# A change to a kernel

A Trainium2 kernel in raw Bass. Each change is traced through the code before it is run; then its result is given, and at the end why.

## The inputs

From the reference program:

~~~python
kernel_name = 'mk_dlrm_tower_d1_rec_r8_ab68e7'
~~~

The reference program's inputs, by name, type and shape:

~~~text
dense_ctx: float32 [2048, 16]
ids: int32 [2048, 39]
tbl_0: float32 [1000, 16]
tbl_1: float32 [125000, 16]
tbl_2: float32 [12500, 16]
tbl_3: float32 [125000, 16]
tbl_4: float32 [12500, 16]
tbl_5: float32 [12500, 16]
tbl_6: float32 [1000, 16]
tbl_7: float32 [12500, 16]
tbl_8: float32 [1250, 16]
tbl_9: float32 [125000, 16]
tbl_10: float32 [1000, 16]
tbl_11: float32 [125000, 16]
tbl_12: float32 [1250, 16]
tbl_13: float32 [1000, 16]
tbl_14: float32 [125000, 16]
tbl_15: float32 [1250, 16]
tbl_16: float32 [12500, 16]
tbl_17: float32 [1000, 16]
tbl_18: float32 [125000, 16]
tbl_19: float32 [1250, 16]
tbl_20: float32 [12500, 16]
tbl_21: float32 [125000, 16]
tbl_22: float32 [12500, 16]
tbl_23: float32 [125000, 16]
tbl_24: float32 [1000, 16]
tbl_25: float32 [1000, 16]
tbl_26: float32 [1250, 16]
tbl_27: float32 [125000, 16]
tbl_28: float32 [1000, 16]
tbl_29: float32 [12500, 16]
tbl_30: float32 [125000, 16]
tbl_31: float32 [125000, 16]
tbl_32: float32 [125000, 16]
tbl_33: float32 [125000, 16]
tbl_34: float32 [12500, 16]
tbl_35: float32 [12500, 16]
tbl_36: float32 [12500, 16]
tbl_37: float32 [12500, 16]
tbl_38: float32 [1250, 16]
W_top1: float32 [272, 512]
b_top1: float32 [512]
W_top2: float32 [512, 256]
b_top2: float32 [256]
W_top3: float32 [256, 1]
L0_rec_W0: float32 [128, 1521, 1]
L0_rec_W1: float32 [128, 4992, 1]
~~~

## The kernel

This version passes the check below.

~~~python
import concourse.bass as bass
from concourse import mybir
from contextlib import ExitStack
B, F, D = 2048, 39, 16
H = 128
P = 128
F1 = F + 1
PARTS = 3
SH = 3
R = SH * F
NSHIFT = (F + 1) // 2
J = -(-NSHIFT // SH)
TILES = B // P
NB = 512
BPT = P * D // NB
CB = 2 * BPT
GB = 2 * P
GROUPS = B // GB
BB = NB // D
C4 = NB // P
HALF = P // 2
HB = HALF // D
NPAIR = 8
SPLIT = (0, 2, 4, 6)
NS = len(SPLIT)
NPART = 4
NSEL = 4
STEPS = J + 1
AHEAD = 5
M1, M2 = 4, 2
MLP_AT = {1: 0, 3: 1, 4: 2, 5: 3}
def t_parity(c):
    return (c // BPT + 1) % 2
def part_buffer(c, j):
    return (NS * c + SPLIT.index(j)) % NPART
def part_before(j):
    back, r = divmod(SPLIT.index(j) - NPART, NS)
    return back, SPLIT[r]
def rows_of(j):
    return min(SH, NSHIFT - SH * j) * F
def build(nc, ids, tables, w0a, w0b, w1t, wt1, wt1d, wt2, wt3, b1, b2, dense_t, consts, out):
    f32, f32r, bf16, i32 = mybir.dt.float32, mybir.dt.float32r, mybir.dt.bfloat16, mybir.dt.int32
    ALU, ACT = mybir.AluOpType, mybir.ActivationFunctionType
    with ExitStack() as ctx:
        def sb(name, shape, dt=f32):
            return ctx.enter_context(nc.sbuf_tensor(name, shape, dt))
        def pb(name, shape, dt=f32):
            return ctx.enter_context(nc.psum_tensor(name, shape, dt))
        def sem(name):
            return ctx.enter_context(nc.semaphore(name))
        idx = sb("idx", [P, 2, F], i32)
        rows = sb("rows", [P, 2, F, D])
        rest = sb("rest", [P, D, F])
        parts = sb("parts", [P, D, PARTS, F], bf16)
        xT = sb("xT", [R, 2, P, D], bf16)
        a_sb = sb("a_sb", [R, 2, NB])
        pairs = sb("pairs", [R, NPAIR, NB])
        pairs_hi = sb("pairs_hi", [R, NPART, NB], f32r)
        pairs_lo = sb("pairs_lo", [R, NPART, NB], f32r)
        h_sb = sb("h_sb", [H, NB])
        hT = sb("hT", [P, C4, H])
        xd = sb("xd", [P, 2, C4, HB, F1])
        g_sb = sb("g_sb", [H, F1, GB])
        w0x = sb("w0x", [R, 2, J, H])
        w0 = sb("w0", [R, J, H])
        w0_hi = sb("w0_hi", [R, J, H], f32r)
        w0_lo = sb("w0_lo", [R, J, H], f32r)
        w1 = sb("w1", [H, F, H])
        wt1_sb = sb("wt1_sb", [P, 2, M1 * P])
        wt1d_sb = sb("wt1d_sb", [D, M1 * P])
        wt2_sb = sb("wt2_sb", [P, M1, M2 * P])
        wt3_sb = sb("wt3_sb", [P, M2])
        b1_sb = sb("b1_sb", [P, M1])
        b2_sb = sb("b2_sb", [P, M2])
        dn = sb("dn", [D, GB])
        z = sb("z", [H, 2, GB])
        u1 = sb("u1", [P, M1, GB])
        u2 = sb("u2", [P, M2, GB])
        y = sb("y", [1, GB])
        NSELC = STEPS * R
        OX, OI, OM = NSELC, NSELC + F, NSELC + F + P
        cst = sb("cst", [P, OM + HB * F1])
        cb = sb("cb", [P, OI + P], bf16)
        select = cb[0:R, 0:NSELC].rearrange("k (u m) -> k u m", u=STEPS)
        unpart = cb[0:R, OX:OX + F]
        ident16 = cb[:, OI:OI + P]
        ident = cst[:, OI:OI + P]
        own = cst[:, OM:OM + HB * F1].rearrange("p (b f) -> p b f", b=HB)
        psel = pb("psel", [P, NSEL, NB])
        ph = pb("ph", [H, NB])
        pg = pb("pg", [H, 2, NB])
        pm = pb("pm", [P, NB])
        pm16 = pm[0:R, :].bitcast(bf16).rearrange("r (d b) -> r d b", b=P)
        s_ids = [sem("s_ids0"), sem("s_ids1")]
        s_gather = [sem("s_gather0"), sem("s_gather1")]
        s_const, s_w0, s_w1, s_mlpw = sem("s_const"), sem("s_w0"), sem("s_w1"), sem("s_mlpw")
        s_setup = sem("s_setup")
        s_split = sem("s_split")
        s_tr, s_xT = sem("s_tr"), sem("s_xT")
        s_sel, s_a = sem("s_sel"), sem("s_a")
        s_pairs, s_main = sem("s_pairs"), sem("s_main")
        s_hi, s_lo = sem("s_hi"), sem("s_lo")
        s_h, s_hTp, s_hT = sem("s_h"), sem("s_hTp"), sem("s_hT")
        s_xp, s_xd = sem("s_xp"), sem("s_xd")
        s_g, s_ga = sem("s_g"), sem("s_ga")
        s_z2, s_z1c, s_z2c = sem("s_z2"), sem("s_z1c"), sem("s_z2c")
        s_mlp, s_act = sem("s_mlp"), sem("s_act")
        s_dn, s_out = sem("s_dn"), sem("s_out")
        block = ctx.enter_context(nc.Block())
        @block.sync
        def _(sp):
            def load_ids(t, p):
                sp.dma_start(idx[:, p, :], ids[t, :, :]).then_inc(s_ids[p], 16)
            load_ids(0, 0)
            load_ids(1, 1)
            sp.dma_start(cst[:, :], consts[:, :]).then_inc(s_const, 16)
            sp.dma_start(w0x[:, 0, :, :], w0a[:, :, :]).then_inc(s_w0, 16)
            sp.dma_start(w0x[:, 1, :, :], w0b[:, :, :]).then_inc(s_w0, 16)
            sp.dma_start(w1[:, :, :], w1t[:, :, :]).then_inc(s_w1, 16)
            sp.dma_start(wt1_sb[:, :, :], wt1[:, :, :]).then_inc(s_mlpw, 16)
            sp.dma_start(wt1d_sb[:, :], wt1d[:, :]).then_inc(s_mlpw, 16)
            sp.dma_start(wt2_sb[:, :, :], wt2[:, :, :]).then_inc(s_mlpw, 16)
            sp.dma_start(wt3_sb[:, :], wt3[:, :]).then_inc(s_mlpw, 16)
            sp.dma_start(b1_sb[:, :], b1[:, :]).then_inc(s_mlpw, 16)
            sp.dma_start(b2_sb[:, :], b2[:, :]).then_inc(s_mlpw, 16)
            sp.dma_start(dn[:, :], dense_t[0, :, :]).then_inc(s_dn, 16)
            with sp.Fori(1, GROUPS) as g:
                for p in range(2):
                    sp.wait_ge(s_gather[p], 16 * F * g)
                    load_ids(2 * g + p, p)
        @block.gpsimd
        def _(pool):
            def gather(g, p, again):
                pool.wait_ge(s_ids[p], 16 * g + 16)
                if again:
                    pool.wait_ge(s_split, 8 * g - 8 + 4 * p + 4)
                if again:
                    pool.wait_ge(s_ids[p], 32)
                for f in range(F):
                    pool.indirect_dma_start(rows[:, p, f, :], None, tables[f][:, :],
                                            bass.IndirectOffsetOnAxis(ap=idx[:, p, f:f + 1], axis=0)
                                            ).then_inc(s_gather[p], 16)
            gather(0, 0, False)
            gather(0, 1, False)
            with pool.Fori(1, GROUPS) as g:
                gather(g, 0, True)
                gather(g, 1, True)
        @block.tensor
        def _(pe):
            def transposes(t, p, half):
                pe.wait_ge(s_split, 4 * t + 4)
                for e in range(D // 2):
                    last = nc.tensor.transpose(pm16[:, e, :], parts[:, half * (D // 2) + e, :, :]
                                               .rearrange("b a f -> b (a f)"), ident16)
                last.then_inc(s_tr, 1)
            def selection(k, c, u):
                cols = xT[:, c // BPT, (c % BPT) * BB:(c % BPT + 1) * BB, :].rearrange("r b d -> r (b d)")
                m = rows_of(u - 1) if u else R
                nc.tensor.matmul(psel[0:m, u % NSEL, :], select[:, u, 0:m], cols,
                                 start=True, stop=True).then_inc(s_sel, 1)
            def free_bank(k, u, first):
                v = u - NSEL
                if v < 0:
                    if first:
                        return
                    v, k = v + STEPS, k - 1
                if v == 0:
                    pe.wait_ge(s_a, k + 1)
                else:
                    pe.wait_ge(s_pairs, J * k + v)
            def select_step(i, c, u, first, final):
                over, v = divmod(u, STEPS)
                kk, cc = CB * i + c + over, c + over
                if final and cc == CB:
                    return
                if v == 0 and cc % BPT == 0:
                    pe.wait_ge(s_xT, 4 * i + 2 * (cc // BPT) + 2)
                free_bank(kk, v, first and cc == 0)
                selection(kk, cc % CB, v)
            def fields(k, c):
                for g in range(C4):
                    b0 = (c % BPT) * BB + g * (P // D)
                    cols = xT[:, c // BPT, b0:b0 + P // D, :].rearrange("r b d -> r (b d)")
                    last = nc.tensor.matmul(pm[:, g * F:(g + 1) * F], cols, unpart, start=True, stop=True)
                last.then_inc(s_xp, 1)
            def transpose_h(k):
                pe.wait_ge(s_h, k + 1)
                for g in range(C4):
                    last = nc.tensor.transpose(pm[:, g * P:(g + 1) * P], h_sb[:, g * P:(g + 1) * P], ident)
                last.then_inc(s_hTp, 1)
            def contract(k, c, rnd, first):
                pe.wait_ge(s_hT, k + 1)
                pe.wait_ge(s_xd, k + 1)
                if not (first and rnd == 0):
                    pe.wait_ge(s_ga, 2 * k + rnd)
                for e in range(2):
                    g = 2 * rnd + e
                    for r in range(2):
                        s = slice(r * HALF, (r + 1) * HALF)
                        last = nc.tensor.matmul(pg[:, r, e * HB * F1:(e + 1) * HB * F1], hT[s, g, :],
                                                xd[s, c % 2, g, :, :].rearrange("p b f -> p (b f)"),
                                                start=True, stop=True)
                last.then_inc(s_g, 1)
            def cin2(g):
                pe.wait_ge(s_ga, 2 * CB * g + 2 * CB)
                for f in range(F):
                    last = nc.tensor.matmul(pm[:, 0:GB], w1[:, f, :], g_sb[:, f, :], start=f == 0, stop=f == F - 1)
                last.then_inc(s_z2, 1)
            def mlp(g, part):
                if part < 2:
                    if part == 0:
                        pe.wait_ge(s_z1c, g + 1)
                        pe.wait_ge(s_z2c, g + 1)
                        pe.wait_ge(s_dn, 16 * g + 16)
                    for e in range(2):
                        m = slice((2 * part + e) * P, (2 * part + e + 1) * P)
                        o = pm[:, e * GB:(e + 1) * GB]
                        nc.tensor.matmul(o, wt1_sb[:, 0, m], z[:, 0, :], start=True, stop=False)
                        nc.tensor.matmul(o, wt1_sb[:, 1, m], z[:, 1, :], start=False, stop=False)
                        last = nc.tensor.matmul(o, wt1d_sb[:, m], dn[:, :], start=False, stop=True)
                elif part == 2:
                    pe.wait_ge(s_act, 4 * g + 2)
                    for e in range(M2):
                        for a in range(M1):
                            last = nc.tensor.matmul(pm[:, e * GB:(e + 1) * GB], wt2_sb[:, a, e * P:(e + 1) * P],
                                                    u1[:, a, :], start=a == 0, stop=a == M1 - 1)
                else:
                    pe.wait_ge(s_act, 4 * g + 3)
                    for a in range(M2):
                        last = nc.tensor.matmul(pm[0:1, 0:GB], wt3_sb[:, a:a + 1], u2[:, a, :],
                                                start=a == 0, stop=a == M2 - 1)
                last.then_inc(s_mlp, 1)
            def group(i, first, final):
                for c in range(CB):
                    k = CB * i + c
                    k0 = first and c == 0
                    fetch = c % BPT == BPT - 2 and not (final and c == CB - 2)
                    t = 2 * i + c // BPT + 1
                    for j in range(J):
                        select_step(i, c, j + AHEAD, first, final)
                        if j in SPLIT:
                            pe.wait_ge(s_lo, NS * k + SPLIT.index(j) + 1)
                        else:
                            pe.wait_ge(s_pairs, J * k + j + 1)
                        if j == 0 and not k0:
                            pe.wait_ge(s_h, k)
                        m, start, stop = rows_of(j), j == 0, j == J - 1
                        if j in SPLIT:
                            n = part_buffer(c, j)
                            hi, lo = pairs_hi[0:m, n, :], pairs_lo[0:m, n, :]
                            nc.tensor.matmul(ph[:, :], w0_hi[0:m, j, :], hi, start=start, stop=False)
                            nc.tensor.matmul(ph[:, :], w0_lo[0:m, j, :], hi, start=False, stop=False)
                            last = nc.tensor.matmul(ph[:, :], w0_hi[0:m, j, :], lo, start=False, stop=stop)
                        else:
                            last = nc.tensor.matmul(ph[:, :], w0[0:m, j, :], pairs[0:m, (J * c + j) % NPAIR, :],
                                                    start=start, stop=stop)
                        last.then_inc(s_main, 1)
                        if j == 0 and c == 1 and not first:
                            pe.wait_ge(s_z2c, i)
                            fields(k - 1, 0)
                        if j == 1 and not k0:
                            pe.wait_ge(s_xd, k)
                            transpose_h(k - 1)
                        if j == 3 and not k0:
                            contract(k - 1, (c - 1) % CB, 0, first and c == 1)
                        if j == 5 and c == 0 and not first:
                            contract(k - 1, CB - 1, 1, False)
                        if j == 3 and fetch:
                            pe.wait_ge(s_hT, k)
                            transposes(t, t_parity(c), 0)
                        if j == 5 and fetch:
                            pe.wait_ge(s_xT, 2 * t + 1)
                            transposes(t, t_parity(c), 1)
                        if j == 5 and not first and c in MLP_AT:
                            pe.wait_ge(s_hT, k)
                            mlp(i - 1, MLP_AT[c])
                    if c == 0 and not first:
                        select_step(i, c, J + AHEAD, first, final)
                        pe.wait_ge(s_hT, k)
                        cin2(i - 1)
                    else:
                        if not k0:
                            contract(k - 1, (c - 1) % CB, 1, False)
                        if fetch:
                            pe.wait_ge(s_xT, 2 * t + 2)
                        elif not first and c in MLP_AT:
                            pe.wait_ge(s_act, 4 * (i - 1) + MLP_AT[c] + 1)
                        elif not k0:
                            pe.wait_ge(s_hT, k)
                        fields(k, c)
                        select_step(i, c, J + AHEAD, first, final)
            pe.wait_ge(s_setup, 1)
            transposes(0, 0, 0)
            pe.wait_ge(s_xT, 1)
            transposes(0, 0, 1)
            pe.wait_ge(s_xT, 2)
            for u in range(AHEAD):
                free_bank(0, u, True)
                selection(0, 0, u)
            pe.wait_ge(s_setup, 4)
            group(0, True, False)
            pe.wait_ge(s_w1, 16)
            pe.wait_ge(s_mlpw, 16 * 6)
            with pe.Fori(1, GROUPS - 1) as i:
                group(i, False, False)
            group(GROUPS - 1, False, True)
            k = CB * GROUPS - 1
            pe.wait_ge(s_xd, k + 1)
            transpose_h(k)
            contract(k, CB - 1, 0, False)
            contract(k, CB - 1, 1, False)
            cin2(GROUPS - 1)
            pe.wait_ge(s_z2c, GROUPS)
            for part in range(4):
                if part:
                    pe.wait_ge(s_act, 4 * (GROUPS - 1) + part)
                mlp(GROUPS - 1, part)
        def g_views(c, rnd, r):
            src = pg[:, r, 0:2 * HB * F1].rearrange("q (e b f) -> q e b f", e=2, b=HB)
            b0 = c * BB + rnd * 2 * (P // D)
            dst = g_sb[:, :, b0:b0 + 2 * (P // D)].rearrange("q f (e r b) -> q r e b f", e=2, r=2)[:, r]
            return dst, src
        @block.scalar
        def _(act):
            def copy(o, i):
                return nc.scalar.activation(o, i, ACT.Copy)
            def copy_xT(t, p, half):
                act.wait_ge(s_tr, 2 * t + half + 1)
                copy(xT[:, p, :, half * (D // 2):(half + 1) * (D // 2)], pm16.rearrange("r d b -> r b d")
                     ).then_inc(s_xT, 1)
            def copy_a(k, c, early):
                act.wait_ge(s_sel, STEPS * k + 1)
                if not early:
                    act.wait_ge(s_pairs, J * (k - 1))
                copy(a_sb[:, c % 2, :], psel[0:R, 0, :]).then_inc(s_a, 1)
            def high(k, c, j, first):
                if j not in SPLIT:
                    return
                m, n = rows_of(j), part_buffer(c, j)
                act.wait_ge(s_pairs, J * k + j + 1)
                back, b = part_before(j)
                if not (first and c + back < 0):
                    act.wait_ge(s_main, J * (k + back) + b + 1)
                copy(pairs_hi[0:m, n, :], pairs[0:m, (J * c + j) % NPAIR, :]).then_inc(s_hi, 1)
            def copy_h(k, k0):
                act.wait_ge(s_main, J * k + J)
                if not k0:
                    act.wait_ge(s_hTp, k)
                copy(h_sb[:, :], ph[:, :]).then_inc(s_h, 1)
            def copy_hT(k, k0):
                act.wait_ge(s_hTp, k + 1)
                if not k0:
                    act.wait_ge(s_g, 2 * k)
                copy(hT[:, :, :], pm[:, :].rearrange("p (g q) -> p g q", g=C4)).then_inc(s_hT, 1)
            def copy_g(k, c, rnd, group):
                act.wait_ge(s_g, 2 * k + rnd + 1)
                if c == 0 and rnd == 0 and group is not None:
                    act.wait_ge(s_z1c, group)
                    act.wait_ge(s_z2, group)
                for r in range(2):
                    last = copy(*g_views(c, rnd, r))
                last.then_inc(s_ga, 1)
            def copy_z(g):
                act.wait_ge(s_ga, 2 * CB * g + 2 * CB)
                copy(z[:, 0, :], g_sb[:, F, :]).then_inc(s_z1c, 1)
                act.wait_ge(s_z2, g + 1)
                copy(z[:, 1, :], pm[:, 0:GB]).then_inc(s_z2c, 1)
            def mlp_out(g, part, last_group):
                act.wait_ge(s_mlp, 4 * g + part + 1)
                if part < 2:
                    for e in range(2):
                        m = 2 * part + e
                        last = nc.scalar.activation(u1[:, m, :], pm[:, e * GB:(e + 1) * GB], ACT.Relu,
                                                    bias=b1_sb[:, m:m + 1])
                elif part == 2:
                    for e in range(2):
                        last = nc.scalar.activation(u2[:, e, :], pm[:, e * GB:(e + 1) * GB], ACT.Relu,
                                                    bias=b2_sb[:, e:e + 1])
                else:
                    last = copy(y[:, :], pm[0:1, 0:GB])
                last.then_inc(s_act, 1)
                if part == 1 and not last_group:
                    act.dma_start(dn[:, :], dense_t[g + 1, :, :]).then_inc(s_dn, 16)
                if part == 3:
                    act.wait_ge(s_act, 4 * g + 4)
                    act.dma_start(out[bass.ts(g, GB), :].rearrange("b a -> a b"), y[:, :]).then_inc(s_out, 16)
            def group(i, first, final):
                for c in range(CB):
                    k = CB * i + c
                    k0 = first and c == 0
                    fetch = c % BPT == BPT - 2 and not (final and c == CB - 2)
                    t = 2 * i + c // BPT + 1
                    more = not (final and c == CB - 1)
                    for j in (3, 4):
                        high(k, c, j, first)
                    if not k0:
                        copy_hT(k - 1, first and c == 1)
                    high(k, c, 5, first)
                    high(k, c, 6, first)
                    if not k0:
                        copy_g(k - 1, (c - 1) % CB, 0, None if first else i)
                    if fetch:
                        copy_xT(t, t_parity(c), 0)
                    if more:
                        copy_a(k + 1, c + 1, k0)
                        high(k + 1, (c + 1) % CB, 0, first and c < CB - 1)
                    if fetch:
                        copy_xT(t, t_parity(c), 1)
                    if not first and c in MLP_AT:
                        mlp_out(i - 1, MLP_AT[c], False)
                    if not first and c == CB - 1:
                        act.wait_ge(s_out, 16 * i)
                    if c == 0 and not first:
                        copy_g(k - 1, CB - 1, 1, None)
                    copy_h(k, k0)
                    if more:
                        high(k + 1, (c + 1) % CB, 1, first and c < CB - 1)
                        high(k + 1, (c + 1) % CB, 2, first and c < CB - 1)
                    if c == 0 and not first:
                        copy_z(i - 1)
                    elif not k0:
                        copy_g(k - 1, (c - 1) % CB, 1, None)
            copy_xT(0, 0, 0)
            copy_xT(0, 0, 1)
            copy_a(0, 0, True)
            high(0, 0, 0, True)
            high(0, 0, 1, True)
            high(0, 0, 2, True)
            group(0, True, False)
            act.wait_ge(s_mlpw, 16 * 6)
            with act.Fori(1, GROUPS - 1) as i:
                group(i, False, False)
            group(GROUPS - 1, False, True)
            k = CB * GROUPS - 1
            copy_hT(k, False)
            copy_g(k, CB - 1, 0, None)
            copy_g(k, CB - 1, 1, None)
            copy_z(GROUPS - 1)
            for part in range(4):
                mlp_out(GROUPS - 1, part, True)
            act.wait_ge(s_out, 16 * GROUPS)
        @block.vector
        def _(dve):
            def split(t, g, p, step, again):
                x = rows[:, p, :, :].rearrange("b f d -> b d f")
                if step == 0:
                    dve.wait_ge(s_gather[p], 16 * F * g + 16 * F)
                    if again:
                        dve.wait_ge(s_tr, 2 * t)
                    ins = nc.vector.tensor_copy(parts[:, :, 0, :], x)
                else:
                    dve.wait_ge(s_split, 4 * t + step)
                    if step == 1:
                        ins = nc.vector.tensor_tensor(rest[:, :, :], x, parts[:, :, 0, :], ALU.subtract)
                    elif step == 2:
                        ins = nc.vector.tensor_copy(parts[:, :, 1, :], rest[:, :, :])
                    else:
                        ins = nc.vector.tensor_tensor(parts[:, :, 2, :], rest[:, :, :], parts[:, :, 1, :], ALU.subtract)
                ins.then_inc(s_split, 1)
            def pair(k, c, j, first):
                m = rows_of(j)
                if j == 0:
                    dve.wait_ge(s_a, k + 1)
                dve.wait_ge(s_sel, STEPS * k + j + 2)
                if not (first and J * c + j < NPAIR):
                    dve.wait_ge(s_main, J * k + j + 1 - NPAIR)
                nc.vector.tensor_tensor(pairs[0:m, (J * c + j) % NPAIR, :], a_sb[0:m, c % 2, :],
                                        psel[0:m, (j + 1) % NSEL, :], ALU.mult).then_inc(s_pairs, 1)
            def low(k, c, j, first):
                if j not in SPLIT:
                    return
                m, n = rows_of(j), part_buffer(c, j)
                dve.wait_ge(s_hi, NS * k + SPLIT.index(j) + 1)
                back, b = part_before(j)
                if not (first and c + back < 0):
                    dve.wait_ge(s_main, J * (k + back) + b + 1)
                nc.vector.tensor_tensor(pairs_lo[0:m, n, :], pairs[0:m, (J * c + j) % NPAIR, :], pairs_hi[0:m, n, :].bitcast(f32),
                                        ALU.subtract).then_inc(s_lo, 1)
            def diagonal(k, c, early):
                dve.wait_ge(s_xp, k + 1)
                if not early:
                    dve.wait_ge(s_g, 2 * k - 2)
                x = pm[:, 0:C4 * F].rearrange("p (g f) -> p g f", g=C4).unsqueeze(2).to_broadcast([P, C4, HB, F])
                o = own[:, :, 0:F].unsqueeze(1).to_broadcast([P, C4, HB, F])
                nc.vector.tensor_tensor(xd[:, c % 2, :, :, 0:F], x, o, ALU.mult).then_inc(s_xd, 1)
            def group(i, first, final):
                for c in range(CB):
                    k = CB * i + c
                    k0 = first and c == 0
                    for j in range(J):
                        pair(k, c, j, first)
                        if j:
                            low(k, c, j - 1, first)
                        elif not k0:
                            low(k - 1, (c - 1) % CB, J - 1, first)
                        if j == (3 if c == 1 and not first else 2) and not k0:
                            diagonal(k - 1, (c - 1) % CB, first and c <= 2)
                        if c % BPT == BPT - 2 and j < 4 and not (final and c == CB - 2):
                            t = 2 * i + c // BPT + 1
                            split(t, i + (c // BPT), (c // BPT + 1) % 2, j, True)
            dve.wait_ge(s_const, 16)
            nc.vector.tensor_copy(cb[:, :], cst[:, 0:OI + P]).then_inc(s_setup, 1)
            dve.wait_ge(s_w0, 32)
            nc.vector.tensor_tensor(w0[:, :, :], w0x[:, 0, :, :], w0x[:, 1, :, :], ALU.add).then_inc(s_setup, 1)
            dve.wait_ge(s_setup, 2)
            nc.vector.tensor_copy(w0_hi[:, :, :], w0[:, :, :]).then_inc(s_setup, 1)
            dve.wait_ge(s_setup, 3)
            nc.vector.tensor_tensor(w0_lo[:, :, :], w0[:, :, :], w0_hi[:, :, :].bitcast(f32), ALU.subtract
                                    ).then_inc(s_setup, 1)
            for p in range(2):
                nc.vector.tensor_copy(xd[:, p, :, :, :], own.unsqueeze(1).to_broadcast([P, C4, HB, F1])
                                      ).then_inc(s_setup, 1)
            dve.wait_ge(s_setup, 6)
            for step in range(4):
                split(0, 0, 0, step, False)
            group(0, True, False)
            with dve.Fori(1, GROUPS - 1) as i:
                group(i, False, False)
            group(GROUPS - 1, False, True)
            k = CB * GROUPS - 1
            low(k, CB - 1, J - 1, False)
            diagonal(k, CB - 1, False)
def constants():
    import numpy as np
    select = np.zeros((P, STEPS, R), np.float32)
    for u in range(STEPS):
        for s in range(SH):
            shift = 0 if u == 0 else SH * (u - 1) + s
            for f in range(F):
                for a in range(PARTS):
                    select[a * F + (f + shift) % F, u, s * F + f] = 1.0
    unpart = np.zeros((P, F), np.float32)
    for a in range(PARTS):
        unpart[a * F + np.arange(F), np.arange(F)] = 1.0
    own = np.zeros((P, HB, F1), np.float32)
    for p in range(P):
        own[p, (p % HALF) // D, :] = 1.0
    return np.ascontiguousarray(np.concatenate(
        [select.reshape(P, -1), unpart, np.eye(P, dtype=np.float32), own.reshape(P, -1)], axis=1))
def kernel(**inputs):
    import numpy as np
    import concourse.bacc as bacc
    from concourse.bass_utils import run_bass_kernel_spmd
    x = {n: np.asarray(a) for n, a in inputs.items()}
    w0 = x["L0_rec_W0"][:, :, 0].reshape(H, F, F)
    w0a = np.zeros((R, J, H), np.float32)
    w0b = np.zeros((R, J, H), np.float32)
    fs = np.arange(F)
    for shift in range(NSHIFT):
        j, s = divmod(shift, SH)
        q = (fs + shift) % F
        w0a[s * F:(s + 1) * F, j, :] = w0[:, fs, q].T
        if shift:
            w0b[s * F:(s + 1) * F, j, :] = w0[:, q, fs].T
    arrays = {
        "ids": np.ascontiguousarray(x["ids"].reshape(TILES, P, F)),
        **{f"tbl_{f}": np.ascontiguousarray(x[f"tbl_{f}"]) for f in range(F)},
        "w0a": w0a, "w0b": w0b,
        "w1t": np.ascontiguousarray(x["L0_rec_W1"][:, :, 0].reshape(H, F, H).transpose(2, 1, 0)),
        "wt1": np.ascontiguousarray(x["W_top1"][0:2 * H].reshape(2, P, M1 * P).transpose(1, 0, 2)),
        "wt1d": np.ascontiguousarray(x["W_top1"][2 * H:]),
        "wt2": np.ascontiguousarray(x["W_top2"].reshape(M1, P, M2 * P).transpose(1, 0, 2)),
        "wt3": np.ascontiguousarray(x["W_top3"].reshape(M2, P).T),
        "b1": np.ascontiguousarray(x["b_top1"].reshape(M1, P).T),
        "b2": np.ascontiguousarray(x["b_top2"].reshape(M2, P).T),
        "dense_t": np.ascontiguousarray(x["dense_ctx"].reshape(GROUPS, GB, D).transpose(0, 2, 1)),
        "consts": constants(),
    }
    nc = bacc.Bacc("TRN2", target_bir_lowering=False, num_devices=1)
    ap = {n: nc.dram_tensor(n, a.shape, mybir.dt.from_np(a.dtype), kind="ExternalInput").ap() for n, a in arrays.items()}
    out = nc.dram_tensor("out", (B, 1), mybir.dt.float32, kind="ExternalOutput").ap()
    build(nc, ap["ids"], [ap[f"tbl_{f}"] for f in range(F)], ap["w0a"], ap["w0b"], ap["w1t"], ap["wt1"], ap["wt1d"],
          ap["wt2"], ap["wt3"], ap["b1"], ap["b2"], ap["dense_t"], ap["consts"], out)
    result = run_bass_kernel_spmd(nc, [arrays], core_ids=[0])
    return result.results[0]["out"]
~~~

## The check

Each version is built for the chip and then run in the instruction-level simulator with its race detector on. The run must end, and the outputs must be finite and agree with the reference within bounds. A version can fail by a data race, a semaphore race, a deadlock, NaN or inf, wrong values, a read of memory that it has not written, or a refusal by the build. The simulator fills memory that was never written with NaN and refuses most reads of bytes that still belong to an earlier tile.

## Change 1, to the kernel above

~~~diff
--- before.py
+++ after.py
@@ -29,6 +29,7 @@
 AHEAD = 5
 M1, M2 = 4, 2
 MLP_AT = {1: 0, 3: 1, 4: 2, 5: 3}
+SUB_AT = {1: 1, 5: 3}
 def t_parity(c):
     return (c // BPT + 1) % 2
 def part_buffer(c, j):
@@ -333,6 +334,14 @@
                 if not early:
                     act.wait_ge(s_pairs, J * (k - 1))
                 copy(a_sb[:, c % 2, :], psel[0:R, 0, :]).then_inc(s_a, 1)
+            def cast_part(t, g, p, step):
+                if step == 0:
+                    act.wait_ge(s_gather[p], 16 * F * g + 16 * F)
+                    act.wait_ge(s_tr, 2 * t)
+                    copy(parts[:, :, 0, :], rows[:, p, :, :].rearrange("b f d -> b d f")).then_inc(s_split, 1)
+                else:
+                    act.wait_ge(s_split, 4 * t + 2)
+                    copy(parts[:, :, 1, :], rest[:, :, :]).then_inc(s_split, 1)
             def high(k, c, j, first):
                 if j not in SPLIT:
                     return
@@ -391,10 +400,14 @@
                     fetch = c % BPT == BPT - 2 and not (final and c == CB - 2)
                     t = 2 * i + c // BPT + 1
                     more = not (final and c == CB - 1)
-                    for j in (3, 4):
-                        high(k, c, j, first)
+                    high(k, c, 3, first)
+                    if fetch:
+                        cast_part(t, i + c // BPT, t_parity(c), 0)
                     if not k0:
                         copy_hT(k - 1, first and c == 1)
+                    high(k, c, 4, first)
+                    if fetch:
+                        cast_part(t, i + c // BPT, t_parity(c), 2)
                     high(k, c, 5, first)
                     high(k, c, 6, first)
                     if not k0:
@@ -420,6 +433,9 @@
                         copy_z(i - 1)
                     elif not k0:
                         copy_g(k - 1, (c - 1) % CB, 1, None)
+            act.wait_ge(s_gather[0], 16 * F)
+            copy(parts[:, :, 0, :], rows[:, 0, :, :].rearrange("b f d -> b d f")).then_inc(s_split, 1)
+            cast_part(0, 0, 0, 2)
             copy_xT(0, 0, 0)
             copy_xT(0, 0, 1)
             copy_a(0, 0, True)
@@ -441,21 +457,13 @@
             act.wait_ge(s_out, 16 * GROUPS)
         @block.vector
         def _(dve):
-            def split(t, g, p, step, again):
-                x = rows[:, p, :, :].rearrange("b f d -> b d f")
-                if step == 0:
-                    dve.wait_ge(s_gather[p], 16 * F * g + 16 * F)
-                    if again:
-                        dve.wait_ge(s_tr, 2 * t)
-                    ins = nc.vector.tensor_copy(parts[:, :, 0, :], x)
+            def subtract_part(t, p, step):
+                dve.wait_ge(s_split, 4 * t + step)
+                if step == 1:
+                    ins = nc.vector.tensor_tensor(rest[:, :, :], rows[:, p, :, :].rearrange("b f d -> b d f"),
+                                                  parts[:, :, 0, :], ALU.subtract)
                 else:
-                    dve.wait_ge(s_split, 4 * t + step)
-                    if step == 1:
-                        ins = nc.vector.tensor_tensor(rest[:, :, :], x, parts[:, :, 0, :], ALU.subtract)
-                    elif step == 2:
-                        ins = nc.vector.tensor_copy(parts[:, :, 1, :], rest[:, :, :])
-                    else:
-                        ins = nc.vector.tensor_tensor(parts[:, :, 2, :], rest[:, :, :], parts[:, :, 1, :], ALU.subtract)
+                    ins = nc.vector.tensor_tensor(parts[:, :, 2, :], rest[:, :, :], parts[:, :, 1, :], ALU.subtract)
                 ins.then_inc(s_split, 1)
             def pair(k, c, j, first):
                 m = rows_of(j)
@@ -495,9 +503,8 @@
                             low(k - 1, (c - 1) % CB, J - 1, first)
                         if j == (3 if c == 1 and not first else 2) and not k0:
                             diagonal(k - 1, (c - 1) % CB, first and c <= 2)
-                        if c % BPT == BPT - 2 and j < 4 and not (final and c == CB - 2):
-                            t = 2 * i + c // BPT + 1
-                            split(t, i + (c // BPT), (c // BPT + 1) % 2, j, True)
+                        if c % BPT == BPT - 2 and j in SUB_AT and not (final and c == CB - 2):
+                            subtract_part(2 * i + c // BPT + 1, t_parity(c), SUB_AT[j])
             dve.wait_ge(s_const, 16)
             nc.vector.tensor_copy(cb[:, :], cst[:, 0:OI + P]).then_inc(s_setup, 1)
             dve.wait_ge(s_w0, 32)
@@ -511,8 +518,8 @@
                 nc.vector.tensor_copy(xd[:, p, :, :, :], own.unsqueeze(1).to_broadcast([P, C4, HB, F1])
                                       ).then_inc(s_setup, 1)
             dve.wait_ge(s_setup, 6)
-            for step in range(4):
-                split(0, 0, 0, step, False)
+            subtract_part(0, 0, 1)
+            subtract_part(0, 0, 3)
             group(0, True, False)
             with dve.Fori(1, GROUPS - 1) as i:
                 group(i, False, False)
~~~

### Trace

1. The diff in order.
 - `SUB_AT = {1: 1, 5: 3}`: a map from DVE's j to a split step.
 - ACT gains `cast_part`: step 0 writes `parts[:, :, 0, :]` from `rows`; step 2 writes `parts[:, :, 1, :]` from `rest`. Both increment `s_split`.
 - ACT `group`: `high` 3, cast 0 if `fetch`, `copy_hT`, `high` 4, cast 2 if `fetch`, then `high` 5 and 6.
 - ACT preamble: the two casts of tile 0 before `copy_xT(0, 0, 0)`.
 - DVE: `split` becomes `subtract_part` (steps 1 and 3). Its `s_gather` and `s_tr` waits go.
 - DVE `group`: subtractions at j = 1 and j = 5 instead of four steps at j = 0..3.
 - DVE preamble: only steps 1 and 3 of tile 0.

2. Constants: J = 7, STEPS = 8, BPT = 4, CB = 8, `SPLIT` = (0, 2, 4, 6). `fetch` holds at c = 2 and c = 6. With i = 0 and c = 2, t = 1, parity 1, g = 0; at c = 6, t = 2, parity 0, g = 1. The arguments `i + c // BPT` and `t_parity(c)` on ACT equal the old DVE ones, so the tile and gather counts match.

3. Are the new operands legal? The casts are ACT `Copy` from SBUF fp32 to SBUF bf16, with a partition dimension and two free dimensions. The Trainium skill says that ScalarE computes in fp32 and that a plain copy runs there; no PSUM write is involved. Values: each bf16 part takes 8 significant bits and the remainders are formed by subtraction as before. This closes.

4. Does losing DVE's `s_gather` wait let step 1 read `rows` too soon? Step 1 waits `s_split` 4t+1, an increment of ACT's cast 0, which waited `16 * F * g + 16 * F`. The order passes through ACT. Pool refills `rows` only after `s_split` reaches 4t+4 of that tile, past step 1. Closed.

5. Can `parts` be overwritten while PE still transposes the earlier tile? Cast 0 waits `s_tr` 2t, both halves of tile t-1. Cast 2 follows on ACT and also waits 4t+2; step 3 waits 4t+3. All three writes lie after that wait. `rest` is rewritten only after 4t+1, hence after the earlier tile's step 3, through `s_split` to PE to `s_tr` to cast 0. Closed.

6. Can different increments meet an `s_split` wait? For tile t the order is ACT, DVE, ACT, DVE, each waiting for the one before, and the next tile's first cast waits for transposes that waited 4t+4. Each value has one possible increment.

7. Start: ACT waits `s_gather[0]` 624 and casts, giving `s_split` 1. DVE step 1, after `s_setup` 6, gives 2, ACT's cast gives 3, DVE's step 3 gives 4. PE's `transposes(0, 0, 0)` then proceeds. No cycle here.

8. Does the second subtraction block the pair that `high` 4 needs? DVE's step 3 is at j = 5, after `pair` 4. ACT's `high(k, c, 4)` waits `s_pairs` 7k+5, given at j = 4, before DVE's wait for 4t+3. `low(k, c, 4)` at j = 5 needs `high` 4, which precedes cast 2. `high` 6 follows cast 2. This half fits, provided that both queues get that far.

9. Does the first subtraction block anything that ACT needs before cast 0? Cast 0 stands at the head of ACT's chunk c; `high` 3 before it returns, since 3 is not in `SPLIT`. The end of ACT's chunk c-1 comes before it:
 - `copy_h(k, k0)`;
 - `high(k + 1, (c + 1) % CB, 1, ...)`, which returns;
 - `high(k + 1, (c + 1) % CB, 2, ...)`, with 2 in `SPLIT`;
 - `copy_g`.
 
 For c-1 = 1 in group 0 that call is `high(2, 2, 2, True)`. Its first wait is `act.wait_ge(s_pairs, J * k + j + 1)` = 14 + 2 + 1 = 17.

10. DVE in chunk 2: j = 0 gives `pair` (`s_pairs` 15) and `low(1, 1, 6)`. j = 1 gives `pair` (`s_pairs` 16) and `low(2, 2, 0)`, whose `s_hi` comes from `high(2, 2, 0)` in the middle of ACT's chunk 1. Then j = 1 is in `SUB_AT` and `c % BPT == BPT - 2`, so `subtract_part(1, 1, 1)` waits `s_split` >= 4·1+1 = 5. Only 4 increments exist, from tile 0. The fifth is `cast_part(1, 0, 1, 0)` on ACT, behind the wait for 17. The seventeenth pair is `pair(2, 2, 2, True)`, DVE's j = 2, behind the wait for 5.

11. Could another increment release either wait? `s_pairs` is incremented only in `pair`, on DVE. `s_split` is incremented only in `cast_part`, the ACT preamble copy and `subtract_part`. Both queues are in order: the Trainium skill's TensorE page gives ACT and DVE strict FIFO, and a sequencer wait stands in program order. In the version before, step 0 on DVE itself waited only for gathers and transposes, so DVE reached j = 2 without ACT. The cycle is real and does not depend on timing.

12. Is anything met earlier? In chunks 0 and 1 `fetch` is false, so no subtraction occurs, and `copy_h(1)` needs `s_main` 14, fed by `low(1, 1, 6)` at DVE j = 0 of chunk 2, before the stop. PE reaches chunk 2 and then waits too, for pairs and `s_xd`.

13. Forecast: the orderings of memory and of `s_split` hold as far as execution goes. At the first fetch chunk, k = 2, ACT waits for `s_pairs` 17 while DVE waits for `s_split` 5, each held behind the other on every schedule. A deadlock is expected, with no earlier fault found.

Verdict before the run: it deadlocks (chance of passing: 2 in 100).

### Result

The version deadlocked.

~~~text
DeadlockException: Deadlock detected!
simulate(): machine quiescent with 6 timeline(s) still parked — deadlock:
  Core 0: DVE waits for ACT, ACT waits for DVE.
  The program has branches, so an instruction said to be still to come may never run.
  Core 0: DVE is stuck at I-3878 (TensorTensor, kernel.py:463): s_split (Sem109) is 4 and must be >= 5. ACT I-2833 (Activation, kernel.py:327) would add 1, but comes 5 instructions after I-2826, where ACT is stuck; 19 more instructions would add to it.
  Core 0: ACT is stuck at I-2826 (EventSemaphore, just before kernel.py:327): s_pairs (Sem114) is 16 and must be >= 17. DVE I-3881 (TensorTensor, kernel.py:475) would add 1, but comes 2 instructions after I-3878, where DVE is stuck; 151 more instructions would add to it.
  Core 0: PL is stuck at I-463 (EventSemaphore, just before kernel.py:141): s_split (Sem109) is 4 and must be >= 8. ACT I-2833 (Activation, kernel.py:327) would add 1, but comes 5 instructions after I-2826, where ACT is stuck; 19 more instructions would add to it.
  Core 0: PE is stuck at I-730 (EventSemaphore, just before kernel.py:190): s_xd (Sem122) is 1 and must be >= 2. DVE I-3883 (TensorTensor, kernel.py:493) would add 1, but comes 3 instructions after I-3878, where DVE is stuck; 22 more instructions would add to it.
  Core 0: SP is stuck at I-5206 (FusedRegOps, just before kernel.py:114): s_gather1 (Sem103) is 624 and must be >= 1248. PL I-466 (DMACopy, kernel.py:141) would add 16, but comes 2 instructions after I-463, where PL is stuck; 38 more instructions would add to it.
~~~

## Trying a fix

Steps 9 to 11 found this fault: DVE's I-3878 needs `s_split` 5 and holds 4, while ACT's I-2826 needs `s_pairs` 17 and holds 16. The `1` key in `SUB_AT` must move behind `pair` 2; moving ACT's cast would instead reorder several calls.

~~~diff
--- before.py
+++ after.py
@@ -30,5 +30,5 @@
 M1, M2 = 4, 2
 MLP_AT = {1: 0, 3: 1, 4: 2, 5: 3}
-SUB_AT = {1: 1, 5: 3}
+SUB_AT = {2: 1, 5: 3}
 def t_parity(c):
     return (c // BPT + 1) % 2
~~~

`pair(2, 2, 2, True)` now gives `s_pairs` 17 before DVE waits for `s_split` 5, so `high` 2 returns and ACT reaches cast 0. `diagonal` also precedes the subtraction, and its `s_xp` and `s_g` waits need only earlier ACT work. Cast 2 still lies between `pair` 4 and the second subtraction. The s_split chain is unchanged. The remaining risk is a hidden race or cycle in a later fetch chunk. Chance of passing: 92 in 100.

The patched version passed the check.

The run bears out the cycle: with the first subtraction behind `pair` 2 the program ends and no later fault shows; the patched version was not run on a chip. The patch cures the fault and keeps both casts on ACT. It gives up only the earlier place of the first subtraction: `pair` 2 and `diagonal` now stand before it in DVE's order. "must move" is too strong: issuing cast 0 before `high` 2 would also break this cycle.

## Why change 1 failed

The rule is that on an in-order queue a wait holds back everything behind it, so two queues stop when each has the other's awaited increment behind its own wait. It comes from the code's waits, with the Trainium skill's strict FIFO for ACT and DVE.

The same `high` wait stands in the first kernel. There it was harmless because DVE made step 0 itself, so no ACT cast stood behind it.

On a chip. It would hang too; that is not run.

The trace in hindsight. The forecast was right. Steps 9 and 10 decided it.

Step 12, "waits too, for pairs and `s_xd`", is false about pairs. At j = 1 of chunk 2 PE needs `s_pairs` 14+1+1 = 16, which has arrived; it is stuck on `s_xd` alone.

Step 11, "DVE reached j = 2 without ACT", is false. `low(2, 2, 0)` at j = 1 waits for `s_hi` 4·2+0+1 = 9, an ACT increment; what DVE did not need was an ACT cast behind the wait for 17.

The first run settles the cycle of steps 9 to 11. The pass of the patched version is consistent with the orderings of steps 4 to 6, and with step 8 for the second subtraction, which stayed at j = 5.

To carry over. When a step moves from one in-order engine to another, list the waits that precede it on the new queue, those at the end of the previous loop trip included, and check that the old engine issues what they need before it waits for the moved step.
